# A change to a kernel

A Trainium2 kernel in Tile. Each change is traced through the code before it is run; then its result is given, and at the end why.

## The reference

~~~python
import numpy as np
import jax
import jax.numpy as jnp
def _softmax(x, axis=-1):
    return jax.nn.softmax(x, axis=axis)
def _gelu(x):
    return jax.nn.gelu(x, approximate=True)
def _silu(x):
    return jax.nn.silu(x)
def _sigmoid(x):
    return jax.nn.sigmoid(x)
def _layernorm(x, axis=-1, eps=1e-05):
    m = jnp.mean(x, axis=axis, keepdims=True)
    v = jnp.var(x, axis=axis, keepdims=True)
    return (x - m) / jnp.sqrt(v + eps)
def _scatter_add(tgt, idx, src, axis=0):
    return tgt.at[idx].add(src)
def _segment_sum(src, seg, n):
    return jax.ops.segment_sum(src, seg, n)
kernel_name = 'mk_hybrid_d1_jaxref_r4_d09ad8'
def setup_inputs(seed: int=0):
    np.random.seed(seed)
    _w = jnp.asarray
    def _L0_attn_a_setup():
        import jax, jax.numpy as jnp
        import numpy as np
        HEADS = 32
        key = jax.random.key(seed)
        ks = jax.random.split(key, 5)
        H = 1024
        B, S = (2, 512)
        w_scale = 1.0 / np.sqrt(H)
        return {'x': jax.random.normal(ks[0], (B, S, H), dtype=jnp.float32), 'attn_qkvw': jax.random.normal(ks[1], (H, 3 * H), dtype=jnp.float32) * w_scale, 'attn_qkvb': jax.random.normal(ks[2], (3 * H,), dtype=jnp.float32) * 0.02, 'attn_ow': jax.random.normal(ks[3], (H, H), dtype=jnp.float32) * w_scale, 'attn_ob': jax.random.normal(ks[4], (H,), dtype=jnp.float32) * 0.02}
    _L0_attn_a_in = _L0_attn_a_setup()
    def _L0_attn_b_setup():
        import jax, jax.numpy as jnp
        import numpy as np
        HDC_DIM = 1024
        N_HEADS = 4
        HEAD_DIM = HDC_DIM // N_HEADS
        def _ste_sign(w):
            alpha = jnp.mean(jnp.abs(w), axis=-1, keepdims=True)
            hard = alpha * jnp.sign(w)
            hard = jnp.where(hard == 0, alpha, hard)
            return jax.lax.stop_gradient(hard - w) + w
        key = jax.random.key(seed)
        kx, kq, kk, kv = jax.random.split(key, 4)
        B, T = (4, 512)
        x = jax.random.normal(kx, (B, T, HDC_DIM), dtype=jnp.float32)
        bv_q = jax.random.normal(kq, (N_HEADS, HEAD_DIM), dtype=jnp.float32) * 0.02
        bv_k = jax.random.normal(kk, (N_HEADS, HEAD_DIM), dtype=jnp.float32) * 0.02
        bv_v = jax.random.normal(kv, (N_HEADS, HEAD_DIM), dtype=jnp.float32) * 0.02
        return {'x': x, 'bv_q': bv_q, 'bv_k': bv_k, 'bv_v': bv_v}
    _L0_attn_b_in = _L0_attn_b_setup()
    def _L0_ffn_setup():
        import jax, jax.numpy as jnp
        import numpy as np
        IN_F = 1024
        OUT_F = 1024
        N_CLUSTERS = 64
        THRESHOLD = 0.01
        TEMPERATURE = 0.1
        BATCH, SEQ = (4, 512)
        key = jax.random.key(seed)
        k1, k2, k3, k4, k5 = jax.random.split(key, 5)
        s = 1.0 / np.sqrt(IN_F)
        return {'input': jax.random.normal(k1, (BATCH, SEQ, IN_F), dtype=jnp.float32), 'weight': jax.random.normal(k2, (OUT_F, IN_F), dtype=jnp.float32) * s, 'bias': jax.random.uniform(k3, (OUT_F,), dtype=jnp.float32, minval=-s, maxval=s), 'centroids': jax.random.normal(k4, (N_CLUSTERS, IN_F), dtype=jnp.float32) * s, 'assignments': jax.random.randint(k5, (OUT_F,), 0, N_CLUSTERS, dtype=jnp.int32)}
    _L0_ffn_in = _L0_ffn_setup()
    _d = {'L0_attn_a_x': _L0_attn_a_in['x'], 'L0_attn_a_attn_qkvw': _L0_attn_a_in['attn_qkvw'], 'L0_attn_a_attn_qkvb': _L0_attn_a_in['attn_qkvb'], 'L0_attn_a_attn_ow': _L0_attn_a_in['attn_ow'], 'L0_attn_a_attn_ob': _L0_attn_a_in['attn_ob'], 'L0_attn_b_bv_q': _L0_attn_b_in['bv_q'], 'L0_attn_b_bv_k': _L0_attn_b_in['bv_k'], 'L0_attn_b_bv_v': _L0_attn_b_in['bv_v'], 'L0_ffn_weight': _L0_ffn_in['weight'], 'L0_ffn_bias': _L0_ffn_in['bias'], 'L0_ffn_centroids': _L0_ffn_in['centroids'], 'L0_ffn_assignments': _L0_ffn_in['assignments']}
    _x0 = _d['L0_attn_a_x']
    _d['L0_attn_a_x'] = jax.random.normal(jax.random.fold_in(jax.random.key(seed), 1), (8, 512, 1024), dtype=_x0.dtype)
    del _x0
    return _d
def reference(L0_attn_a_x, L0_attn_a_attn_qkvw, L0_attn_a_attn_qkvb, L0_attn_a_attn_ow, L0_attn_a_attn_ob, L0_attn_b_bv_q, L0_attn_b_bv_k, L0_attn_b_bv_v, L0_ffn_weight, L0_ffn_bias, L0_ffn_centroids, L0_ffn_assignments):
    def _L0_attn_a_ref(x, attn_qkvw, attn_qkvb, attn_ow, attn_ob):
        import jax, jax.numpy as jnp
        import numpy as np
        HEADS = 32
        B, S, H = x.shape
        hd = H // HEADS
        scale = 1.0 / np.sqrt(hd)
        qkv = x @ attn_qkvw + attn_qkvb
        qkv = qkv.reshape(B, S, 3, HEADS, hd)
        q = jnp.transpose(qkv[:, :, 0], (0, 2, 1, 3))
        k = jnp.transpose(qkv[:, :, 1], (0, 2, 1, 3))
        v = jnp.transpose(qkv[:, :, 2], (0, 2, 1, 3))
        scores = jnp.einsum('bhqd,bhkd->bhqk', q, k) * scale
        probs = jax.nn.softmax(scores, axis=-1)
        ctx = jnp.einsum('bhqk,bhkd->bhqd', probs, v)
        ctx = jnp.transpose(ctx, (0, 2, 1, 3)).reshape(B, S, H)
        return ctx @ attn_ow + attn_ob
    def _L0_attn_b_ref(x, bv_q, bv_k, bv_v):
        import jax, jax.numpy as jnp
        import numpy as np
        HDC_DIM = 1024
        N_HEADS = 4
        HEAD_DIM = HDC_DIM // N_HEADS
        def _ste_sign(w):
            alpha = jnp.mean(jnp.abs(w), axis=-1, keepdims=True)
            hard = alpha * jnp.sign(w)
            hard = jnp.where(hard == 0, alpha, hard)
            return jax.lax.stop_gradient(hard - w) + w
        B, T, D = x.shape
        H, HD = (N_HEADS, HEAD_DIM)
        scale = HD ** (-0.5)
        q_bind = _ste_sign(bv_q)
        k_bind = _ste_sign(bv_k)
        v_bind = _ste_sign(bv_v)
        xh = x.reshape(B, T, H, HD)
        Q = xh * q_bind
        K = xh * k_bind
        V = xh * v_bind
        scores = jnp.einsum('bthd,bshd->bhts', Q, K) * scale
        causal = jnp.tril(jnp.ones((T, T), dtype=bool))
        attn = jnp.where(causal, jax.nn.sigmoid(scores * 4.0), 0.0)
        out = jnp.einsum('bhts,bshd->bthd', attn, V)
        return out.reshape(B, T, D)
    def _L0_ffn_ref(input, weight, bias, centroids, assignments):
        import jax, jax.numpy as jnp
        import numpy as np
        IN_F = 1024
        OUT_F = 1024
        N_CLUSTERS = 64
        THRESHOLD = 0.01
        TEMPERATURE = 0.1
        BATCH, SEQ = (4, 512)
        shape = input.shape
        x = input.reshape(-1, shape[-1])
        dots = jax.nn.softmax(x @ centroids.T / TEMPERATURE, axis=-1)
        hits = dots > THRESHOLD
        query_sel = jnp.any(hits, axis=1)
        cluster_sel = jnp.any(hits, axis=0)
        row_sel = cluster_sel[assignments]
        dense = x @ weight.T + bias
        out = jnp.where(query_sel[:, None] & row_sel[None, :], dense, jnp.zeros((), dense.dtype))
        return out.reshape(*shape[:-1], -1)
    x = L0_attn_a_x
    x = x + _L0_attn_a_ref(_layernorm(x, axis=-1), L0_attn_a_attn_qkvw, L0_attn_a_attn_qkvb, L0_attn_a_attn_ow, L0_attn_a_attn_ob)
    x = x + _L0_ffn_ref(_layernorm(x, axis=-1), L0_ffn_weight, L0_ffn_bias, L0_ffn_centroids, L0_ffn_assignments)
    x = x + _L0_attn_b_ref(_layernorm(x, axis=-1), L0_attn_b_bv_q, L0_attn_b_bv_k, L0_attn_b_bv_v)
    x = x + _L0_ffn_ref(_layernorm(x, axis=-1), L0_ffn_weight, L0_ffn_bias, L0_ffn_centroids, L0_ffn_assignments)
    return x
_drawn_inputs = setup_inputs
def setup_inputs(seed=0):
    import zlib
    import numpy as np
    out = dict(_drawn_inputs(seed))
    spreads = {}
    factors = {'L0_attn_b_bv_q': 64.0, 'L0_attn_b_bv_k': 64.0}
    for name, (base, spread) in spreads.items():
        noise = np.random.default_rng([zlib.crc32(name.encode()), seed]).standard_normal(out[name].shape)
        drawn = base * np.exp(spread * noise) if base else spread * noise
        out[name] = jnp.asarray(drawn.astype(out[name].dtype))
    for name, factor in factors.items():
        out[name] = (out[name] * factor).astype(out[name].dtype)
    return out
~~~

## The kernel

This version passes the check below.

~~~python
from contextlib import ExitStack
import numpy as np
import concourse.bass as bass
import concourse.tile as tile
from concourse import mybir
from concourse.bass import ts
from concourse.masks import make_identity
from concourse._compat import with_exitstack
F32 = mybir.dt.float32
I32 = mybir.dt.int32
AF = mybir.ActivationFunctionType
ALU = mybir.AluOpType
AX = mybir.AxisListType
PSUM = bass.MemoryType.PSUM
DRAM = bass.MemoryType.DRAM
P = 128
B, S, H = 8, 512, 1024
NT = B * S
NC = H // P
TPB = S // P
NTILE = NT // P
HEADS_A, HD_A = 32, 32
GH = P // HD_A
SCALE_A = 1.0 / float(np.sqrt(HD_A))
HEADS_B, HD_B = 4, 256
SIG_SCALE = 4.0 * HD_B ** -0.5
NCL = 64
THRESHOLD = 0.01
INV_TEMP = 1.0 / 0.1
EPS = 1e-5
class Consts:
    def __init__(self, nc, pool):
        self.ident = pool.tile([P, P], F32, name="ident")
        make_identity(nc, self.ident)
        self.eps = pool.tile([P, 1], F32, name="eps")
        nc.vector.memset(self.eps, EPS)
        self.ones = pool.tile([P, P], F32, name="ones")
        nc.vector.memset(self.ones, 1.0)
def layernorm(nc, pool, cst, tiles, outs):
    n = len(tiles)
    mv = pool.tile([P, n, 2], F32, tag="ln_mv", name="ln_mv")
    for i, x in enumerate(tiles):
        st = pool.tile([P, 2, 6], F32, tag="ln_st", name="ln_st")
        for j in range(2):
            nc.vector.bn_stats(st[:, j, :], x[:, ts(j, H // 2)])
        nc.vector.bn_aggr(mv[:, i, :], st)
    rstd = pool.tile([P, n], F32, tag="ln_rstd", name="ln_rstd")
    nc.scalar.activation(rstd, mv[:, :, 1], AF.Sqrt, bias=cst.eps)
    nc.vector.reciprocal(rstd, rstd)
    for i, (x, o) in enumerate(zip(tiles, outs)):
        nc.vector.tensor_scalar(o, x, mv[:, i, 0:1], rstd[:, i : i + 1], ALU.subtract, ALU.mult)
def transpose_rows(nc, psum, cst, src, dst):
    for half in range(2):
        tp = psum.tile([P, 4, P], F32, tag="tp", name="tp")
        for j in range(4):
            nc.tensor.transpose(tp[:, j, :], src[:, ts(half * 4 + j, P)], cst.ident)
        if half == 0:
            nc.vector.tensor_copy(dst[:, 0:4, :], tp)
        else:
            nc.scalar.copy(dst[:, 4:8, :], tp)
def softmax_attention(ctx, tc, cst, x, qkvw, qkvb, ow, ob, x1):
    nc = tc.nc
    ctx = ctx.enter_context(ExitStack())
    def sb(name, bufs):
        return ctx.enter_context(tc.tile_pool(name=name, bufs=bufs, reuse_waits="tile"))
    def ps(name, bufs):
        return ctx.enter_context(tc.tile_pool(name=name, bufs=bufs, space=PSUM, reuse_waits="tile"))
    fixed, big, wpool, xpool, small = sb("a_fixed", 1), sb("a_big", 2), sb("a_w", 2), sb("a_x", 3), sb("a_small", 6)
    qk, vp, pp, ptp = sb("a_qk", 2), sb("a_v", 2), sb("a_p", 6), sb("a_pt", 2)
    ps_s, ps_t, ps_m = ps("a_ps_s", 2), ps("a_ps_t", 2), ps("a_ps_m", 2)
    qkvb_s = fixed.tile([P, 3 * NC], F32, name="qkvb_s")
    nc.sync.dma_start(qkvb_s, qkvb)
    ow_s = fixed.tile([P, NC, H], F32, name="ow_s")
    ob_s = fixed.tile([P, H], F32, name="ob_s")
    w_view = qkvw.rearrange("(c p) n -> p c n", p=P)
    def load_norm(b):
        xT = big.tile([P, NC, S], F32, tag="xT", name=f"xT_{b}")
        for i in range(TPB):
            xt = xpool.tile([P, H], F32, tag="x", name=f"x_{b}_{i}")
            nc.sync.dma_start(xt, x[ts(b * TPB + i, P), :])
            layernorm(nc, small, cst, [xt], [xt])
            transpose_rows(nc, ps_t, cst, xt, xT[:, :, ts(i, P)])
        return xT
    def load_weights(g):
        ws = []
        for t in range(3):
            w = wpool.tile([P, NC, P], F32, tag=f"w{t}", name=f"w{t}_{g}")
            nc.sync.dma_start(w, w_view[:, :, ts(t * NC + g, P)])
            ws.append(w)
        return ws
    def project(g, ws, xT):
        outs = []
        for t in range(3):
            acc = ps_m.tile([P, S], F32, tag="mm", name="mm")
            for c in range(NC):
                nc.tensor.matmul(acc, ws[t][:, c, :], xT[:, c, :], start=(c == 0), stop=(c == NC - 1))
            bias = qkvb_s[:, t * NC + g : t * NC + g + 1]
            o = qk.tile([P, S], F32, tag=f"qkv{t}", name=f"qkv{t}")
            if t == 0:
                nc.vector.tensor_scalar(o, acc, bias, SCALE_A, ALU.add, ALU.mult)
            else:
                nc.scalar.activation(o, acc, AF.Identity, bias=bias)
            outs.append(o)
        tp = ps_t.tile([P, TPB, P], F32, tag="tp", name="tp")
        for k in range(TPB):
            nc.tensor.transpose(tp[:, k, :], outs[2][:, ts(k, P)], cst.ident)
        v = vp.tile([P, TPB, P], F32, tag="v", name="v")
        nc.vector.tensor_copy(v, tp)
        return outs[0], outs[1], v
    def attend(qT, kT, v, ctxT_g):
        for qt in range(TPB):
            scs = []
            for hp in range(GH // 2):
                sc = ps_s.tile([P, 2, S], F32, tag="sc", name="sc")
                for j in range(2):
                    rows = ts(hp * 2 + j, HD_A)
                    nc.tensor.matmul(sc[:, j, :], qT[rows, ts(qt, P)], kT[rows, :], start=True, stop=True)
                scs.append(sc)
            pT = ptp.tile([P, GH, TPB, P], F32, tag="pT", name="pT")
            for hp, sc in enumerate(scs):
                nmax = small.tile([P, 2], F32, tag="nmax", name="nmax")
                nc.vector.tensor_reduce(nmax, sc, AX.X, ALU.max, negate=True)
                den = small.tile([P, 2], F32, tag="den", name="den")
                probs = []
                for j in range(2):
                    p = pp.tile([P, S], F32, tag="p", name="p")
                    nc.scalar.activation(
                        p, sc[:, j, :], AF.Exp, bias=nmax[:, j : j + 1], accum_out=den[:, j : j + 1]
                    )
                    probs.append(p)
                nc.vector.reciprocal(den, den)
                for j, p in enumerate(probs):
                    nc.vector.tensor_scalar_mul(p, p, den[:, j : j + 1])
                    tp = ps_t.tile([P, TPB, P], F32, tag="tp", name="tp")
                    for k in range(TPB):
                        nc.tensor.transpose(tp[:, k, :], p[:, ts(k, P)], cst.ident)
                    if j == 0:
                        nc.vector.tensor_copy(pT[:, hp * 2 + j, :, :], tp)
                    else:
                        nc.scalar.copy(pT[:, hp * 2 + j, :, :], tp)
            av = ps_m.tile([P, P], F32, tag="mm", name="av")
            for k in range(TPB):
                for h in range(GH):
                    rows = ts(h, HD_A)
                    nc.tensor.matmul(
                        av[rows, :], v[:, k, rows], pT[:, h, k, :], start=(k == 0), stop=(k == TPB - 1)
                    )
            nc.scalar.copy(ctxT_g[:, ts(qt, P)], av)
    def project_out(b, ctxT):
        for i in range(TPB):
            xt = xpool.tile([P, H], F32, tag="x", name=f"r_{b}_{i}")
            nc.sync.dma_start(xt, x[ts(b * TPB + i, P), :])
            nc.gpsimd.tensor_tensor(xt, xt, ob_s, ALU.add)
            for half in range(2):
                acc = ps_m.tile([P, S], F32, tag="mm", name="mm")
                for c in range(NC):
                    nc.tensor.matmul(
                        acc, ctxT[:, c, ts(i, P)], ow_s[:, c, ts(half, S)], start=(c == 0), stop=(c == NC - 1)
                    )
                nc.vector.tensor_tensor(xt[:, ts(half, S)], acc, xt[:, ts(half, S)], ALU.add)
            nc.gpsimd.dma_start(x1[b][ts(i, P), :], xt)
    for pair in range(B // 2):
        bs = (2 * pair, 2 * pair + 1)
        xTs = [load_norm(b) for b in bs]
        ctxTs = [big.tile([P, NC, S], F32, tag="ctxT", name=f"ctxT_{b}") for b in bs]
        steps = [(g, j) for g in range(NC) for j in range(2)]
        ws, ahead = None, None
        for n in range(len(steps) + 1):
            now = ahead
            if n < len(steps):
                g, j = steps[n]
                if j == 0:
                    ws = load_weights(g)
                ahead = (g, j, project(g, ws, xTs[j]))
            if pair == 0 and n == 0:
                nc.sync.dma_start(ow_s, ow.rearrange("(c p) n -> p c n", p=P))
                nc.sync.dma_start(ob_s, ob.partition_broadcast(P))
            if now is not None:
                g, j, qkv = now
                attend(*qkv, ctxTs[j][:, g, :])
        for j, b in enumerate(bs):
            project_out(b, ctxTs[j])
class Ffn:
    def __init__(self, ctx, tc, cst, wT, bias, cT, assign):
        self.tc, self.cst, self.assign = tc, cst, assign
        nc = tc.nc
        pool = ctx.enter_context(tc.tile_pool(name="f_fixed", bufs=1, reuse_waits="tile"))
        self.cT = pool.tile([P, NC, NCL], F32, name="cT_s")
        nc.sync.dma_start(self.cT, cT.rearrange("(c p) n -> p c n", p=P))
        self.wT = pool.tile([P, NC, H], F32, name="wT_s")
        for c in range(NC):
            nc.sync.dma_start(self.wT[:, c, :], wT[ts(c, P), :])
        self.bias = pool.tile([P, H], F32, name="fb_s")
        nc.sync.dma_start(self.bias, bias.partition_broadcast(P))
        self.row_sel = pool.tile([P, H], F32, name="row_sel")
        self.query_sel = pool.tile([P, NTILE], F32, name="query_sel")
        self.hits = pool.tile([P, NCL], F32, name="hits")
    def run(self, x, dense_tile, dense_done):
        nc, cst = self.tc.nc, self.cst
        with ExitStack() as ctx:
            def sb(name, bufs):
                return ctx.enter_context(self.tc.tile_pool(name=name, bufs=bufs, reuse_waits="tile"))
            def ps(name, bufs):
                return ctx.enter_context(self.tc.tile_pool(name=name, bufs=bufs, space=PSUM, reuse_waits="tile"))
            xpool, tpool, small = sb("f_x", 3), sb("f_xT", 2), sb("f_small", 4)
            ps_t, ps_g, ps_d = ps("f_ps_t", 2), ps("f_ps_g", 2), ps("f_ps_d", 4)
            for t in range(NTILE):
                xt = xpool.tile([P, H], F32, tag="x", name=f"fx_{t}")
                nc.sync.dma_start(xt, x[t // TPB][ts(t % TPB, P), :])
                layernorm(nc, small, cst, [xt], [xt])
                xT = tpool.tile([P, NC, P], F32, tag="xT", name=f"fxT_{t}")
                transpose_rows(nc, ps_t, cst, xt, xT)
                logits = ps_g.tile([P, NCL], F32, tag="g", name="logits")
                for c in range(NC):
                    nc.tensor.matmul(logits, xT[:, c, :], self.cT[:, c, :], start=(c == 0), stop=(c == NC - 1))
                nmax = small.tile([P, 1], F32, tag="nmax", name="nmax")
                nc.vector.tensor_reduce(nmax, logits, AX.X, ALU.max)
                nc.vector.tensor_scalar_mul(nmax, nmax, -INV_TEMP)
                e = small.tile([P, NCL], F32, tag="e", name="e")
                den = small.tile([P, 1], F32, tag="den", name="den")
                nc.scalar.activation(e, logits, AF.Exp, bias=nmax, scale=INV_TEMP, accum_out=den)
                nc.vector.reciprocal(den, den)
                nc.vector.tensor_scalar(e, e, den, THRESHOLD, ALU.mult, ALU.is_gt)
                nc.vector.tensor_reduce(self.query_sel[:, t : t + 1], e, AX.X, ALU.max)
                if t == 0:
                    nc.vector.tensor_copy(self.hits, e)
                else:
                    nc.vector.tensor_max(self.hits, self.hits, e)
                d = dense_tile(t)
                for half in range(2):
                    cols = ts(half, S)
                    acc = ps_d.tile([P, S], F32, tag="d", name="acc")
                    for c in range(NC):
                        nc.tensor.matmul(acc, xT[:, c, :], self.wT[:, c, cols], start=(c == 0), stop=(c == NC - 1))
                    nc.vector.tensor_tensor(d[:, cols], acc, self.bias[:, cols], ALU.add)
                dense_done(t, d)
            self._rows(xpool, small, ps_g, ps_d)
    def _rows(self, pool, small, ps_g, ps_d):
        nc = self.tc.nc
        cluster = small.tile([NCL, 1], I32, tag="iota", name="cluster")
        nc.gpsimd.iota(cluster, pattern=[[0, 1]], base=0, channel_multiplier=1)
        cluster_f = small.tile([NCL, 1], F32, tag="iota_f", name="cluster_f")
        nc.vector.tensor_copy(cluster_f, cluster)
        assign = pool.tile([NCL, H], I32, tag="x", name="assign")
        nc.sync.dma_start(assign, self.assign.partition_broadcast(NCL))
        one_hot = pool.tile([NCL, H], F32, tag="x", name="one_hot")
        nc.vector.tensor_copy(one_hot, assign)
        nc.vector.tensor_scalar(one_hot, one_hot, cluster_f, None, ALU.is_equal)
        count = ps_g.tile([NCL, P], F32, tag="g", name="count")
        nc.tensor.matmul(count, self.hits, self.cst.ones, start=True, stop=True)
        cluster_sel = small.tile([NCL, P], F32, tag="e", name="cluster_sel")
        nc.vector.tensor_scalar(cluster_sel, count, 0.0, None, ALU.is_gt)
        for half in range(2):
            acc = ps_d.tile([P, S], F32, tag="d", name="acc")
            nc.tensor.matmul(acc, cluster_sel, one_hot[:, ts(half, S)], start=True, stop=True)
            nc.vector.tensor_copy(self.row_sel[:, ts(half, S)], acc)
    def gate(self, t, d, x):
        nc = self.tc.nc
        nc.vector.scalar_tensor_tensor(d, d, self.query_sel[:, t : t + 1], self.row_sel, ALU.mult, ALU.mult)
        nc.gpsimd.tensor_tensor(x, x, d, ALU.add)
def ste_sign(nc, pool, w, n, name):
    parts = w.shape[0]
    alpha = pool.tile([parts, n], F32, name=f"alpha_{name}")
    nc.vector.tensor_reduce(alpha, w, AX.X, ALU.add, apply_absolute_value=True)
    nc.vector.tensor_scalar_mul(alpha, alpha, 1.0 / HD_B)
    hard = pool.tile([parts, n, HD_B], F32, name=f"hard_{name}")
    nc.vector.tensor_scalar(hard, w, 0.0, 2.0, ALU.is_ge, ALU.mult)
    for h in range(n):
        nc.vector.tensor_scalar(hard[:, h, :], hard[:, h, :], -1.0, alpha[:, h : h + 1], ALU.add, ALU.mult)
    nc.vector.tensor_tensor(hard, hard, w, ALU.subtract)
    nc.vector.tensor_tensor(hard, hard, w, ALU.add)
    return hard
def bindings(tc, cst, pool, bv_q, bv_k, bv_v):
    nc = tc.nc
    qk_bind = pool.tile([P, NC], F32, name="qk_bind")
    v_bind = pool.tile([P, HEADS_B, HD_B], F32, name="v_bind")
    with ExitStack() as ctx:
        prep = ctx.enter_context(tc.tile_pool(name="prep", bufs=1, reuse_waits="tile"))
        psum = ctx.enter_context(tc.tile_pool(name="prep_ps", bufs=2, space=PSUM, reuse_waits="tile"))
        binds = []
        for name, src in (("q", bv_q), ("k", bv_k)):
            w = prep.tile([HEADS_B, 1, HD_B], F32, name=f"w_{name}")
            nc.sync.dma_start(w[:, 0, :], src)
            binds.append(ste_sign(nc, prep, w, 1, name))
        qkb = prep.tile([HEADS_B, HD_B], F32, name="qkb")
        nc.vector.tensor_tensor(qkb, binds[0][:, 0, :], binds[1][:, 0, :], ALU.mult)
        for j in range(2):
            tp = psum.tile([P, HEADS_B], F32, tag="tp", name="tp")
            nc.tensor.transpose(tp, qkb[:, ts(j, P)], cst.ident[:HEADS_B, :HEADS_B])
            nc.vector.tensor_copy(qk_bind.rearrange("p (h j) -> p h j", j=2)[:, :, j], tp)
        w = prep.tile([P, HEADS_B, HD_B], F32, name="w_v")
        nc.sync.dma_start(w.rearrange("p h d -> p (h d)"), bv_v.rearrange("h d -> (h d)").partition_broadcast(P))
        nc.vector.tensor_copy(v_bind, ste_sign(nc, prep, w, HEADS_B, "v"))
    return qk_bind, v_bind.rearrange("p h d -> p (h d)")
def sigmoid_attention(ctx, tc, cst, ffn, x1, dense, qk_bind, v_bind, x3):
    nc = tc.nc
    ctx = ctx.enter_context(ExitStack())
    def sb(name, bufs):
        return ctx.enter_context(tc.tile_pool(name=name, bufs=bufs, reuse_waits="tile"))
    def ps(name, bufs):
        return ctx.enter_context(tc.tile_pool(name=name, bufs=bufs, space=PSUM, reuse_waits="tile"))
    big, kpool, apool, dpool, lpool, small = (
        sb("c_big", 2), sb("c_k", 1), sb("c_a", 3), sb("c_d", 2), sb("c_l", 2), sb("c_small", 4)
    )
    ps_t, ps_s, ps_o = ps("c_ps_t", 2), ps("c_ps_s", 3), ps("c_ps_o", 2)
    for b in range(B):
        x2 = big.tile([P, TPB, H], F32, tag="x2", name=f"x2_{b}")
        xT = big.tile([P, NC, S], F32, tag="xT", name=f"cxT_{b}")
        v = big.tile([P, TPB, H], F32, tag="v", name=f"cv_{b}")
        for i in range(TPB):
            t = b * TPB + i
            nc.sync.dma_start(x2[:, i, :], x1[b][ts(i, P), :])
            d = dpool.tile([P, H], F32, tag="d", name=f"d_{t}")
            nc.sync.dma_start(d, dense[b][ts(i, P), :])
            ffn.gate(t, d, x2[:, i, :])
            xn = lpool.tile([P, H], F32, tag="xn", name=f"xn_{t}")
            layernorm(nc, small, cst, [x2[:, i, :]], [xn])
            transpose_rows(nc, ps_t, cst, xn, xT[:, :, ts(i, P)])
            nc.gpsimd.tensor_tensor(v[:, i, :], xn, v_bind, ALU.mult)
        kT = kpool.tile([P, NC, S], F32, tag="kT", name=f"kT_{b}")
        for c in range(NC):
            nc.scalar.activation(kT[:, c, :], xT[:, c, :], AF.Copy, scale=qk_bind[:, c : c + 1])
        for hp in range(HEADS_B // 2):
            ats = []
            for h in (2 * hp, 2 * hp + 1):
                at = apool.tile([P, TPB, S], F32, tag="at", name=f"at_{b}_{h}")
                for i in range(TPB):
                    n = S - i * P
                    sc = ps_s.tile([P, S], F32, tag="sc", name="sc")
                    for c in range(2):
                        nc.tensor.matmul(
                            sc[:, :n], kT[:, 2 * h + c, ts(i, P)], xT[:, 2 * h + c, i * P :],
                            start=(c == 0), stop=(c == 1),
                        )
                    nc.scalar.activation(at[:, i, i * P :], sc[:, :n], AF.Sigmoid, scale=SIG_SCALE)
                    nc.gpsimd.affine_select(
                        out=at[:, i, ts(i, P)], in_=at[:, i, ts(i, P)], pattern=[[1, P]],
                        compare_op=ALU.is_ge, fill=0.0, base=0, channel_multiplier=-1,
                    )
                ats.append(at)
            cols = ts(hp, 2 * HD_B)
            for j in range(TPB):
                acc = ps_o.tile([P, 2, HD_B], F32, tag="o", name="acc")
                for k, at in enumerate(ats):
                    for i in range(j + 1):
                        nc.tensor.matmul(
                            acc[:, k, :], at[:, i, ts(j, P)], v[:, i, ts(2 * hp + k, HD_B)],
                            start=(i == 0), stop=(i == j),
                        )
                nc.vector.tensor_tensor(
                    x2[:, j, cols], acc.rearrange("p k d -> p (k d)"), x2[:, j, cols], ALU.add
                )
        for i in range(TPB):
            nc.gpsimd.dma_start(x3[b][ts(i, P), :], x2[:, i, :])
@with_exitstack
def block_kernel(ctx, tc, x, qkvw, qkvb, ow, ob, bv_q, bv_k, bv_v, wT, fbias, cT, assign, out):
    nc = tc.nc
    const = ctx.enter_context(tc.tile_pool(name="const", bufs=1))
    dram = ctx.enter_context(tc.tile_pool(name="dram", bufs=1, space=DRAM))
    cst = Consts(nc, const)
    qk_bind, v_bind = bindings(tc, cst, const, bv_q, bv_k, bv_v)
    x1 = [dram.tile([S, H], F32, name=f"x1_{b}") for b in range(B)]
    dense = [dram.tile([S, H], F32, name=f"dense_{b}") for b in range(B)]
    x3 = [dram.tile([S, H], F32, name=f"x3_{b}") for b in range(B)]
    with ExitStack() as stage:
        softmax_attention(stage, tc, cst, x, qkvw, qkvb, ow, ob, x1)
    ffn = Ffn(ctx, tc, cst, wT, fbias, cT, assign)
    with tc.tile_pool(name="b_dense", bufs=3, reuse_waits="tile") as dpool:
        ffn.run(
            x1,
            lambda t: dpool.tile([P, H], F32, tag="d", name=f"bd_{t}"),
            lambda t, d: nc.gpsimd.dma_start(dense[t // TPB][ts(t % TPB, P), :], d),
        )
    with ExitStack() as stage:
        sigmoid_attention(stage, tc, cst, ffn, x1, dense, qk_bind, v_bind, x3)
    with tc.tile_pool(name="d_dense", bufs=1, reuse_waits="tile") as dpool:
        kept = [dpool.tile([P, H], F32, tag=f"d{t}", name=f"dd_{t}") for t in range(NTILE)]
        ffn.run(x3, lambda t: kept[t], lambda t, d: None)
        with tc.tile_pool(name="d_x", bufs=4, reuse_waits="tile") as xpool:
            for t in range(NTILE):
                xt = xpool.tile([P, H], F32, tag="x", name=f"dx_{t}")
                nc.sync.dma_start(xt, x3[t // TPB][ts(t % TPB, P), :])
                ffn.gate(t, kept[t], xt)
                nc.scalar.dma_start(out[ts(t, P), :], xt)
def kernel(**inputs):
    import concourse.bacc as bacc
    from concourse.bass_utils import run_bass_kernel_spmd
    a = {k: np.asarray(v) for k, v in inputs.items()}
    arrays = {
        "x": a["L0_attn_a_x"].reshape(NT, H),
        "qkvw": a["L0_attn_a_attn_qkvw"],
        "qkvb": a["L0_attn_a_attn_qkvb"].reshape(3 * NC, P).T,
        "ow": a["L0_attn_a_attn_ow"],
        "ob": a["L0_attn_a_attn_ob"],
        "bv_q": a["L0_attn_b_bv_q"],
        "bv_k": a["L0_attn_b_bv_k"],
        "bv_v": a["L0_attn_b_bv_v"],
        "wT": a["L0_ffn_weight"].T,
        "fbias": a["L0_ffn_bias"],
        "cT": a["L0_ffn_centroids"].T,
        "assign": a["L0_ffn_assignments"],
    }
    arrays = {f"in_{k}": np.ascontiguousarray(v) for k, v in arrays.items()}
    nc = bacc.Bacc("TRN2", target_bir_lowering=False, num_devices=1)
    args = [
        nc.dram_tensor(k, v.shape, mybir.dt.from_np(v.dtype), kind="ExternalInput").ap() for k, v in arrays.items()
    ]
    args.append(nc.dram_tensor("out_x", (NT, H), F32, kind="ExternalOutput").ap())
    with tile.TileContext(nc) as tc:
        block_kernel(tc, *args)
    r = run_bass_kernel_spmd(nc, [arrays], core_ids=[0])
    return r.results[0]["out_x"].reshape(B, S, H)
~~~

## The check

Each version is built for the chip and then run in the instruction-level simulator with its race detector on. The run must end, and the outputs must be finite and agree with the reference within bounds. A version can fail by a data race, a semaphore race, a deadlock, NaN or inf, wrong values, a read of memory that it has not written, or a refusal by the build. The simulator fills memory that was never written with NaN and refuses most reads of bytes that still belong to an earlier tile. Tile gives a tile its slot at its first write; tiles of one tag take their slots in the order in which the code first writes them, while other ready work may be reordered; a deadlock over slots is found when the kernel is built. The race detector takes semaphore waits and drains, with what follows from them, as order. Queue order serves between TensorE's matmuls and transposes, except in the row-tile case below; on another engine it does not order a compute instruction's write after an earlier compute instruction's read, whatever the distance. It also counts as data races, when nothing orders them, two engines on one PSUM bank and 32-partition quadrant, reads included; two matmuls from different row tiles of one tiling mode into one bank and quadrant; and two Pool instructions in which different Q7 cores both read or both write the same 16 partitions, the cores being counted from each operand's start partition. A wait on an engine's compute instruction covers its earlier compute instructions. Most reads of SBUF or PSUM bytes last written under another tensor's name are refused, padding included.

## Change 1, to the kernel above

~~~diff
--- before.py
+++ after.py
@@ -1,4 +1,6 @@
+from collections import deque
 from contextlib import ExitStack
+from functools import partial
 import numpy as np
 import concourse.bass as bass
 import concourse.tile as tile
@@ -7,6 +9,7 @@
 from concourse.masks import make_identity
 from concourse._compat import with_exitstack
 F32 = mybir.dt.float32
+BF16 = mybir.dt.bfloat16
 I32 = mybir.dt.int32
 AF = mybir.ActivationFunctionType
 ALU = mybir.AluOpType
@@ -58,128 +61,270 @@
             nc.vector.tensor_copy(dst[:, 0:4, :], tp)
         else:
             nc.scalar.copy(dst[:, 4:8, :], tp)
-def softmax_attention(ctx, tc, cst, x, qkvw, qkvb, ow, ob, x1):
+class Filler:
+    def __init__(self):
+        self.queue, self.done = deque(), set()
+    def add(self, pieces, mark=None):
+        self.queue.extend(pieces)
+        if mark is not None:
+            self.queue.append((0.0, mark))
+    def _run_one(self):
+        weight, what = self.queue.popleft()
+        if callable(what):
+            what()
+        else:
+            self.done.add(what)
+        return weight
+    def total(self):
+        return sum(w for w, _ in self.queue)
+    def take(self, budget):
+        while self.queue and budget > 1e-6:
+            budget -= self._run_one()
+    def until(self, mark):
+        while mark not in self.done:
+            self._run_one()
+def softmax_attention(ctx, tc, cst, x, qkvw, qkvb, vb, ow, ob, x1):
     nc = tc.nc
     ctx = ctx.enter_context(ExitStack())
     def sb(name, bufs):
         return ctx.enter_context(tc.tile_pool(name=name, bufs=bufs, reuse_waits="tile"))
     def ps(name, bufs):
         return ctx.enter_context(tc.tile_pool(name=name, bufs=bufs, space=PSUM, reuse_waits="tile"))
-    fixed, big, wpool, xpool, small = sb("a_fixed", 1), sb("a_big", 2), sb("a_w", 2), sb("a_x", 3), sb("a_small", 6)
-    qk, vp, pp, ptp = sb("a_qk", 2), sb("a_v", 2), sb("a_p", 6), sb("a_pt", 2)
-    ps_s, ps_t, ps_m = ps("a_ps_s", 2), ps("a_ps_t", 2), ps("a_ps_m", 2)
+    fixed, big, wpool, xpool, rpool = sb("a_fixed", 1), sb("a_big", 2), sb("a_w", 2), sb("a_x", 4), sb("a_r", 2)
+    small, qkpool, vpool, ptp, tmp = sb("a_small", 4), sb("a_qk", 3), sb("a_v", 3), sb("a_pt", 2), sb("a_tmp", 2)
+    ps_s, ps_a, ps_m = ps("a_ps_s", 1), ps("a_ps_a", 1), ps("a_ps_m", 2)
     qkvb_s = fixed.tile([P, 3 * NC], F32, name="qkvb_s")
     nc.sync.dma_start(qkvb_s, qkvb)
+    vb_s = fixed.tile([P, H], F32, name="vb_s")
     ow_s = fixed.tile([P, NC, H], F32, name="ow_s")
     ob_s = fixed.tile([P, H], F32, name="ob_s")
+    ident_h = fixed.tile([P, P], BF16, name="ident_h")
+    nc.vector.tensor_copy(ident_h, cst.ident)
+    ones_h = fixed.tile([P, P], BF16, name="ones_h")
+    nc.vector.memset(ones_h, 1.0)
+    parts = [fixed.tile([P, TPB, GH, HD_A], BF16, name=f"parts_{i}") for i in range(2)]
+    for t in parts:
+        nc.vector.memset(t, 0.0)
     w_view = qkvw.rearrange("(c p) n -> p c n", p=P)
-    def load_norm(b):
-        xT = big.tile([P, NC, S], F32, tag="xT", name=f"xT_{b}")
-        for i in range(TPB):
-            xt = xpool.tile([P, H], F32, tag="x", name=f"x_{b}_{i}")
-            nc.sync.dma_start(xt, x[ts(b * TPB + i, P), :])
-            layernorm(nc, small, cst, [xt], [xt])
-            transpose_rows(nc, ps_t, cst, xt, xT[:, :, ts(i, P)])
-        return xT
-    def load_weights(g):
+    xTs, ctxTs, state = {}, {}, {}
+    filler = Filler()
+    def norm_tasks(b):
+        xTs[b] = big.tile([P, NC, S], F32, tag="xT", name=f"xT_{b}")
+        tiles = [xpool.tile([P, H], F32, tag="x", name=f"x_{b}_{i}") for i in range(TPB)]
+        st = {}
+        def load():
+            for i, t in enumerate(tiles):
+                nc.sync.dma_start(t, x[ts(b * TPB + i, P), :])
+        def stats(i):
+            if i == 0:
+                st["mv"] = small.tile([P, TPB, 2], F32, tag="ln_mv", name="ln_mv")
+            part = small.tile([P, 2, 6], F32, tag="ln_st", name="ln_st")
+            for j in range(2):
+                nc.vector.bn_stats(part[:, j, :], tiles[i][:, ts(j, H // 2)])
+            nc.vector.bn_aggr(st["mv"][:, i, :], part)
+        def root():
+            st["rstd"] = small.tile([P, TPB], F32, tag="ln_rstd", name="ln_rstd")
+            nc.scalar.activation(st["rstd"], st["mv"][:, :, 1], AF.Sqrt, bias=cst.eps)
+            nc.vector.reciprocal(st["rstd"], st["rstd"])
+        def scale(i):
+            nc.vector.tensor_scalar(
+                tiles[i], tiles[i], st["mv"][:, i, 0:1], st["rstd"][:, i : i + 1], ALU.subtract, ALU.mult
+            )
+        def half(i, k):
+            def go():
+                tp = ps_m.tile([P, 4, P], F32, tag="mm", name="tp")
+                for j in range(4):
+                    nc.tensor.transpose(tp[:, j, :], tiles[i][:, ts(k * 4 + j, P)], cst.ident)
+                dst = xTs[b][:, ts(k, 4), ts(i, P)]
+                if k == 0:
+                    nc.vector.tensor_copy(dst, tp)
+                else:
+                    nc.scalar.copy(dst, tp)
+            return go
+        side = [load] + [partial(stats, i) for i in range(TPB)] + [root] + [partial(scale, i) for i in range(TPB)]
+        return side, [(0.45, half(i, k)) for i in range(TPB) for k in range(2)]
+    def load_weights(n):
+        g = n % NC
         ws = []
         for t in range(3):
-            w = wpool.tile([P, NC, P], F32, tag=f"w{t}", name=f"w{t}_{g}")
+            w = wpool.tile([P, NC, P], F32, tag=f"w{t}", name=f"w{t}_{n}")
             nc.sync.dma_start(w, w_view[:, :, ts(t * NC + g, P)])
             ws.append(w)
-        return ws
-    def project(g, ws, xT):
-        outs = []
-        for t in range(3):
-            acc = ps_m.tile([P, S], F32, tag="mm", name="mm")
-            for c in range(NC):
-                nc.tensor.matmul(acc, ws[t][:, c, :], xT[:, c, :], start=(c == 0), stop=(c == NC - 1))
-            bias = qkvb_s[:, t * NC + g : t * NC + g + 1]
-            o = qk.tile([P, S], F32, tag=f"qkv{t}", name=f"qkv{t}")
-            if t == 0:
-                nc.vector.tensor_scalar(o, acc, bias, SCALE_A, ALU.add, ALU.mult)
-            else:
-                nc.scalar.activation(o, acc, AF.Identity, bias=bias)
-            outs.append(o)
-        tp = ps_t.tile([P, TPB, P], F32, tag="tp", name="tp")
-        for k in range(TPB):
-            nc.tensor.transpose(tp[:, k, :], outs[2][:, ts(k, P)], cst.ident)
-        v = vp.tile([P, TPB, P], F32, tag="v", name="v")
-        nc.vector.tensor_copy(v, tp)
-        return outs[0], outs[1], v
-    def attend(qT, kT, v, ctxT_g):
+        state[n] = {"w": ws}
+    def project_pieces(n):
+        b, g = divmod(n, NC)
+        st, pieces = state[n], []
+        def qk(t, c):
+            def go():
+                if c == 0:
+                    st["acc"] = ps_m.tile([P, S], F32, tag="mm", name="mm")
+                nc.tensor.matmul(st["acc"], st["w"][t][:, c, :], xTs[b][:, c, :], start=(c == 0), stop=(c == NC - 1))
+                if c == NC - 1:
+                    bias = qkvb_s[:, t * NC + g : t * NC + g + 1]
+                    o = qkpool.tile([P, S], F32, tag=f"qk{t}", name=f"qk{t}_{n}")
+                    if t == 0:
+                        nc.vector.tensor_scalar(o, st["acc"], bias, SCALE_A, ALU.add, ALU.mult)
+                    else:
+                        nc.scalar.activation(o, st["acc"], AF.Identity, bias=bias)
+                    st["q" if t == 0 else "k"] = o
+            return go
+        def v(i, half):
+            def go():
+                if i == 0 and half == 0:
+                    st["acc"] = ps_m.tile([P, TPB, P], F32, tag="mm", name="mm")
+                for c in range(half * 4, half * 4 + 4):
+                    nc.tensor.matmul(
+                        st["acc"][:, i, :], xTs[b][:, c, ts(i, P)], st["w"][2][:, c, :],
+                        start=(c == 0), stop=(c == NC - 1),
+                    )
+                if i == TPB - 1 and half == 1:
+                    o = vpool.tile([P, TPB, P], F32, tag="v", name=f"v_{n}")
+                    bias = vb_s[:, ts(g, P)].unsqueeze(1).to_broadcast([P, TPB, P])
+                    nc.vector.tensor_tensor(o, st["acc"], bias, ALU.add)
+                    st["v"] = o
+            return go
+        for t in range(2):
+            pieces += [(0.86, qk(t, c)) for c in range(NC)]
+        pieces += [(0.87, v(i, half)) for i in range(TPB) for half in range(2)]
+        return pieces
+    def out_pieces(b, k):
+        i, half = divmod(k, 2)
+        st = {}
+        def mm(c):
+            def go():
+                if c == 0:
+                    if half == 0:
+                        st["r"] = rpool.tile([P, H], F32, tag="r", name=f"r_{b}_{i}")
+                        nc.sync.dma_start(st["r"], x[ts(b * TPB + i, P), :])
+                        nc.gpsimd.tensor_tensor(st["r"], st["r"], ob_s, ALU.add)
+                        state[("r", b, i)] = st["r"]
+                    st["acc"] = ps_m.tile([P, S], F32, tag="mm", name="mm")
+                nc.tensor.matmul(
+                    st["acc"], ctxTs[b][:, c, ts(i, P)], ow_s[:, c, ts(half, S)], start=(c == 0), stop=(c == NC - 1)
+                )
+                if c == NC - 1:
+                    r = state[("r", b, i)]
+                    nc.vector.tensor_tensor(r[:, ts(half, S)], st["acc"], r[:, ts(half, S)], ALU.add)
+                    if half == 1:
+                        nc.gpsimd.dma_start(x1[b][ts(i, P), :], state.pop(("r", b, i)))
+            return go
+        return [(0.86, mm(c)) for c in range(NC)]
+    def rows_step(n, qt):
+        st = state[n]
+        if qt == 0:
+            st["nmax"] = small.tile([P, TPB, GH], F32, tag="nmax", name=f"nmax_{n}")
+        sc = ps_s.tile([P, GH, S], F32, tag="sc", name="sc")
+        for h in range(GH):
+            rows = ts(h, HD_A)
+            nc.tensor.matmul(sc[:, h, :], st["q"][rows, ts(qt, P)], st["k"][rows, :], start=True, stop=True)
+        nc.vector.tensor_reduce(st["nmax"][:, qt, :], sc, AX.X, ALU.max, negate=True)
+    def split_max(n):
+        st = state[n]
+        part, rest = parts[n % 2], small.tile([P, TPB, GH], F32, tag="rest", name="rest")
+        nc.vector.tensor_copy(part[:, :, :, 0], st["nmax"])
+        nc.vector.tensor_tensor(rest, st["nmax"], part[:, :, :, 0], ALU.subtract)
+        nc.vector.tensor_copy(part[:, :, :, 1], rest)
+        nc.vector.tensor_tensor(rest, rest, part[:, :, :, 1], ALU.subtract)
+        nc.vector.tensor_copy(part[:, :, :, 2], rest)
+    def turn_max(n):
+        st = state[n]
+        tp = ps_m.tile([P, TPB, P], BF16, tag="mm", name="tpm")
         for qt in range(TPB):
-            scs = []
-            for hp in range(GH // 2):
-                sc = ps_s.tile([P, 2, S], F32, tag="sc", name="sc")
-                for j in range(2):
-                    rows = ts(hp * 2 + j, HD_A)
-                    nc.tensor.matmul(sc[:, j, :], qT[rows, ts(qt, P)], kT[rows, :], start=True, stop=True)
-                scs.append(sc)
-            pT = ptp.tile([P, GH, TPB, P], F32, tag="pT", name="pT")
-            for hp, sc in enumerate(scs):
-                nmax = small.tile([P, 2], F32, tag="nmax", name="nmax")
-                nc.vector.tensor_reduce(nmax, sc, AX.X, ALU.max, negate=True)
-                den = small.tile([P, 2], F32, tag="den", name="den")
-                probs = []
-                for j in range(2):
-                    p = pp.tile([P, S], F32, tag="p", name="p")
-                    nc.scalar.activation(
-                        p, sc[:, j, :], AF.Exp, bias=nmax[:, j : j + 1], accum_out=den[:, j : j + 1]
-                    )
-                    probs.append(p)
-                nc.vector.reciprocal(den, den)
-                for j, p in enumerate(probs):
-                    nc.vector.tensor_scalar_mul(p, p, den[:, j : j + 1])
-                    tp = ps_t.tile([P, TPB, P], F32, tag="tp", name="tp")
-                    for k in range(TPB):
-                        nc.tensor.transpose(tp[:, k, :], p[:, ts(k, P)], cst.ident)
-                    if j == 0:
-                        nc.vector.tensor_copy(pT[:, hp * 2 + j, :, :], tp)
-                    else:
-                        nc.scalar.copy(pT[:, hp * 2 + j, :, :], tp)
-            av = ps_m.tile([P, P], F32, tag="mm", name="av")
-            for k in range(TPB):
-                for h in range(GH):
-                    rows = ts(h, HD_A)
-                    nc.tensor.matmul(
-                        av[rows, :], v[:, k, rows], pT[:, h, k, :], start=(k == 0), stop=(k == TPB - 1)
-                    )
-            nc.scalar.copy(ctxT_g[:, ts(qt, P)], av)
-    def project_out(b, ctxT):
-        for i in range(TPB):
-            xt = xpool.tile([P, H], F32, tag="x", name=f"r_{b}_{i}")
-            nc.sync.dma_start(xt, x[ts(b * TPB + i, P), :])
-            nc.gpsimd.tensor_tensor(xt, xt, ob_s, ALU.add)
-            for half in range(2):
-                acc = ps_m.tile([P, S], F32, tag="mm", name="mm")
-                for c in range(NC):
-                    nc.tensor.matmul(
-                        acc, ctxT[:, c, ts(i, P)], ow_s[:, c, ts(half, S)], start=(c == 0), stop=(c == NC - 1)
-                    )
-                nc.vector.tensor_tensor(xt[:, ts(half, S)], acc, xt[:, ts(half, S)], ALU.add)
-            nc.gpsimd.dma_start(x1[b][ts(i, P), :], xt)
-    for pair in range(B // 2):
-        bs = (2 * pair, 2 * pair + 1)
-        xTs = [load_norm(b) for b in bs]
-        ctxTs = [big.tile([P, NC, S], F32, tag="ctxT", name=f"ctxT_{b}") for b in bs]
-        steps = [(g, j) for g in range(NC) for j in range(2)]
-        ws, ahead = None, None
-        for n in range(len(steps) + 1):
-            now = ahead
-            if n < len(steps):
-                g, j = steps[n]
-                if j == 0:
-                    ws = load_weights(g)
-                ahead = (g, j, project(g, ws, xTs[j]))
-            if pair == 0 and n == 0:
+            nc.tensor.transpose(tp[:, qt, :], parts[n % 2][:, qt, :, :].rearrange("p h c -> p (h c)"), ident_h)
+        st["shift"] = small.tile([P, S], BF16, tag="shift", name=f"shift_{n}")
+        nc.scalar.copy(st["shift"], tp.rearrange("p t q -> p (t q)"))
+    def keys_step(n, kt):
+        st = state[n]
+        sc = ps_s.tile([P, GH, S], F32, tag="sc", name="sc")
+        for h in range(GH):
+            rows = ts(h, HD_A)
+            nc.tensor.matmul(sc[:, h, :], st["k"][rows, ts(kt, P)], st["q"][rows, :], start=True, stop=False)
+        for h in range(GH):
+            rows = ts(h, HD_A)
+            nc.tensor.matmul(sc[:, h, :], ones_h[rows, :], st["shift"][rows, :], start=False, stop=True)
+        pT = ptp.tile([P, GH, S], F32, tag="pT", name=f"pT_{n}_{kt}")
+        nc.scalar.activation(pT, sc, AF.Exp)
+        st["pT", kt] = pT
+    def values_step(n, kt):
+        st = state[n]
+        if kt == 0:
+            st["av"] = ps_a.tile([P, S], F32, tag="av", name="av")
+            st["den"] = ps_a.tile([P, S], F32, tag="den", name="den")
+        pT, ends = st.pop(("pT", kt)), dict(start=(kt == 0), stop=(kt == TPB - 1))
+        for h in range(GH):
+            rows = ts(h, HD_A)
+            nc.tensor.matmul(st["av"][rows, :], st["v"][:, kt, rows], pT[:, h, :], **ends)
+        for h in range(GH):
+            nc.tensor.matmul(st["den"][ts(h, HD_A), :], cst.ones[:, :HD_A], pT[:, h, :], **ends)
+    def normalize(n):
+        b, g = divmod(n, NC)
+        if g == 0:
+            ctxTs[b] = big.tile([P, NC, S], F32, tag="ctxT", name=f"ctxT_{b}")
+        st = state.pop(n)
+        rden = tmp.tile([P, S], F32, tag="rden", name="rden")
+        nc.vector.reciprocal(rden, st["den"])
+        nc.vector.tensor_tensor(ctxTs[b][:, g, :], st["av"], rden, ALU.mult)
+    units = B * NC
+    side = deque()
+    def between(share):
+        if side:
+            side.popleft()()
+        filler.take(share)
+    with tc.manual_schedule():
+        load_weights(0)
+        tasks, pieces = norm_tasks(0)
+        for task in tasks + [piece for _, piece in pieces]:
+            task()
+        nc.sync.dma_start(vb_s, vb.partition_broadcast(P))
+        load_weights(1)
+        for n in range(2):
+            for _, piece in project_pieces(n):
+                piece()
+            if n == 0:
                 nc.sync.dma_start(ow_s, ow.rearrange("(c p) n -> p c n", p=P))
                 nc.sync.dma_start(ob_s, ob.partition_broadcast(P))
-            if now is not None:
-                g, j, qkv = now
-                attend(*qkv, ctxTs[j][:, g, :])
-        for j, b in enumerate(bs):
-            project_out(b, ctxTs[j])
+            load_weights(n + 2)
+        for n in range(-1, units):
+            b, g = divmod(n, NC)
+            ahead = n + 2
+            if n >= 0 and ahead + 1 < units:
+                load_weights(ahead + 1)
+            if n >= 0 and b + 1 < B:
+                if g == 1:
+                    tasks, turns = norm_tasks(b + 1)
+                    side.extend(tasks)
+                if g == 4:
+                    filler.add(turns)
+            if n >= 0 and ahead < units:
+                filler.add(project_pieces(ahead), mark=ahead)
+            m = n - 1
+            if m >= NC:
+                filler.add(out_pieces(m // NC - 1, m % NC))
+            share = filler.total() / 8
+            for i in range(TPB):
+                if n + 1 < units:
+                    rows_step(n + 1, i)
+                if i == 0 and n >= 1:
+                    values_step(n - 1, TPB - 1)
+                    normalize(n - 1)
+                between(share)
+                if n >= 0:
+                    keys_step(n, i)
+                    if i > 0:
+                        values_step(n, i - 1)
+                if i == TPB - 1 and n + 1 < units:
+                    split_max(n + 1)
+                between(share)
+            if ahead < units and n >= 0:
+                filler.until(ahead)
+            if n + 1 < units:
+                turn_max(n + 1)
+        values_step(units - 1, TPB - 1)
+        normalize(units - 1)
+        filler.take(1e9)
+        for k in range(NC):
+            for _, piece in out_pieces(B - 1, k):
+                piece()
 class Ffn:
     def __init__(self, ctx, tc, cst, wT, bias, cT, assign):
         self.tc, self.cst, self.assign = tc, cst, assign
@@ -353,7 +498,7 @@
         for i in range(TPB):
             nc.gpsimd.dma_start(x3[b][ts(i, P), :], x2[:, i, :])
 @with_exitstack
-def block_kernel(ctx, tc, x, qkvw, qkvb, ow, ob, bv_q, bv_k, bv_v, wT, fbias, cT, assign, out):
+def block_kernel(ctx, tc, x, qkvw, qkvb, vb, ow, ob, bv_q, bv_k, bv_v, wT, fbias, cT, assign, out):
     nc = tc.nc
     const = ctx.enter_context(tc.tile_pool(name="const", bufs=1))
     dram = ctx.enter_context(tc.tile_pool(name="dram", bufs=1, space=DRAM))
@@ -363,7 +508,7 @@
     dense = [dram.tile([S, H], F32, name=f"dense_{b}") for b in range(B)]
     x3 = [dram.tile([S, H], F32, name=f"x3_{b}") for b in range(B)]
     with ExitStack() as stage:
-        softmax_attention(stage, tc, cst, x, qkvw, qkvb, ow, ob, x1)
+        softmax_attention(stage, tc, cst, x, qkvw, qkvb, vb, ow, ob, x1)
     ffn = Ffn(ctx, tc, cst, wT, fbias, cT, assign)
     with tc.tile_pool(name="b_dense", bufs=3, reuse_waits="tile") as dpool:
         ffn.run(
@@ -390,6 +535,7 @@
         "x": a["L0_attn_a_x"].reshape(NT, H),
         "qkvw": a["L0_attn_a_attn_qkvw"],
         "qkvb": a["L0_attn_a_attn_qkvb"].reshape(3 * NC, P).T,
+        "vb": a["L0_attn_a_attn_qkvb"][2 * H :],
         "ow": a["L0_attn_a_attn_ow"],
         "ob": a["L0_attn_a_attn_ob"],
         "bv_q": a["L0_attn_b_bv_q"],
~~~

### Trace

1. The diff in order.
   - Imports and `BF16`.
   - `Filler`: a queue of weighted pieces with marks.
   - Pools of `softmax_attention`: `ps_s` and `ps_a` with one buffer, `ps_m` with two; new `a_r`, `a_tmp`, `vb_s`, `ident_h`, `ones_h`, and two `parts`.
   - `norm_tasks`: tags `x` (4), `xT` (2), PSUM `mm`.
   - `load_weights(n)`: tags `w0` to `w2` (2), and `state[n]`.
   - `project_pieces` and `out_pieces`: PSUM `mm`, tags `qk0`, `qk1`, `v`, `r`.
   - `rows_step`, `split_max`, `turn_max`, `keys_step`, `values_step`, `normalize`: scores in both orientations, with the row maximum added through a bf16 matmul.
   - The driver under `tc.manual_schedule()`.
   - `vb` passed through `block_kernel` and `kernel`.

2. PSUM space. `sc` is [128,4,512] fp32, four banks. `av` and `den` take one each, and `mm` takes two. The total is 8 of 8, so it fits.

3. SBUF in bytes per partition.
   - Fixed: 96+4096+32768+4096+256+256+2048 = 43616.
   - Big 65536, weights 24576, x 16384, r 8192.
   - Small: (32+64+32+64+64+1024)×4 = 5120.
   - qk 12288, v 6144, pT 16384, tmp 4096. The stage sums to 202336.
   - Constants: 512+32+512+32+4096 = 5184.
   - Total 207520. The SBUF page of the Trainium skill gives about 208 KiB usable, so about 5,300 remain.

4. Do row tiles share a bank? In `rows_step` and `keys_step`, row tile h writes `sc[:, h, :]`, which is bank h alone. The bf16 matmul with `start=False` uses the same rows h and bank h, and adds onto bits set by that bank's own start. In `values_step` all contractions cover 128 rows and each h writes its own quadrant, in separate banks for `av` and `den`. No two row tiles meet in a bank.

5. Is the shift right? `parts` holds [q, qt, h, c], with c = 0..2 written and the remainder zeroed by memset. The transpose gives row h*32+c, so `ones_h[rows, :]` sums three bf16 parts of the negated maximum for head h and query q. The transpose takes bf16 input, identity and output, with even contiguous runs of 128. `split_max` reads `nmax` after all four `rows_step` calls. The values hold up.

6. The v accumulator keeps four groups in one bank. Group i runs all eight c before group i+1 starts, so clearing the bits hurts no open sum. `normalize` has one PSUM input per instruction. These operands are legal.

7. Slots under program order.
   - `qk` at iteration n: n, n+1 and the newly written n+2 are live, three of three.
   - `v_{n+3}` is written in iteration n+1 after `values_step(n, 3)`.
   - `pT` i+1 follows `values_step` i-1.
   - `av` of n+1 is written at i=1, after `normalize(n)` at i=0.
   - `xT_{b+1}` starts at g=4, after `xT_{b-1}` was last used in iteration 8b-3.
   - `mm`: `turn_max` opens one tile beside at most one open accumulator.
   None of these waits on a later instruction.

8. Weights at the start. The calls are 0 and 1, then `load_weights(n + 2)` gives 2 and 3. At loop n=0, `load_weights(ahead + 1)` is again 3. Can this second load get a slot of two? w_2 is unread and holds one. The first w_3 has no reader and can be released after its DMA. The Tile description says that slots come from a free pool, so the duplicate can take the dead tile's slot. A strictly rotating choice would wait on w_2, whose readers come later; the printed lines do not show that choice. This is a possible deadlock, not a shown one. Later trips load n+3 when only w_{n+2} is unread.

9. Does the filler empty? `share` is total/8 and `take` runs eight times, each consuming at least its share to within 1e-6 or emptying the queue. Nothing of positive weight remains at the end of an iteration, and `until` pops a trailing mark. Norm tasks number 10, popped over g=1 and g=2, before the turns at g=4. Dependencies by Python state are met: `state[2]` gets q in iteration 0 and is read by `rows_step(2)` in iteration 1.

10. Is every output piece issued? The lines are `m = n - 1`, `if m >= NC`, `filler.add(out_pieces(m // NC - 1, m % NC))`.
    - First: n=9, m=8, giving `out_pieces(0, 0)`. `ctxT_0` was finished by `normalize(7)` in iteration 8.
    - Middle: n=16, m=15, giving `(0, 7)`; `ctxT_2` is first written at n=17, so its slot is free.
    - Late: n=57, m=56, giving `(6, 0)`.
    - Last: `range(-1, units)` ends at n=63, so m=62, giving `(6, 6)`.
    The piece `(6, 7)` needs m=63, hence n=64, which does not occur.

11. Does the tail supply it? After the loop come `values_step(63, 3)`, `normalize(63)`, `filler.take(1e9)` and `out_pieces(B - 1, k)` for k=0..7. B-1 is 7, so these are all batch 7. The filler only holds what was added, and `(6, 7)` never was.

12. What is lost? `divmod(7, 2)` is i=3, half=1. Only half 1 executes `nc.gpsimd.dma_start(x1[b][ts(i, P), :], state.pop(...))`. Rows 384 to 511 of `x1_6` are therefore never written by any instruction. `state[("r", 6, 3)]` just stays behind, and its tile's last access is the half 0 add, so no wait hangs on it.

13. Who reads those rows? `ffn.run` at t = 6*4+3 = 27 does `nc.sync.dma_start(xt, x[t // TPB][ts(t % TPB, P), :])`, reading `x1_6` rows 384 to 511. `sigmoid_attention` reads them again at b=6, i=3. The memory is unwritten, thus NaN in the simulator, and would pass through layernorm into the hits and the output.

14. Weighing. The missing `out_pieces(6, 7)` is certain on every schedule. Its first effect is a DMA read of never-written DRAM in the first FFN pass; NaN in the output is the consequence. The duplicate weight load is only a possible build deadlock. The forecast is a failure by a read of unwritten memory, with NaN as the nearest alternative label.

Verdict before the run: it reads memory that it has not written, or goes out of bounds (chance of passing: 3 in 100).

### Result

The version produced NaN or inf.

~~~text
NonfiniteError: x1_6_127 has 131072 nan elements, 100%
~~~

## Trying a fix

Steps 10 to 13 found this fault. `x1_6` in the message is batch 6, and 131072 is 128×1024, the rows 384 to 511 that `out_pieces(6, 7)` alone stores; 127 is likely an instance number. A repair must issue that piece once, after `(6, 6)`.

~~~diff
--- before.py
+++ after.py
@@ -322,4 +322,5 @@
         values_step(units - 1, TPB - 1)
         normalize(units - 1)
+        filler.add(out_pieces(B - 2, NC - 1))
         filler.take(1e9)
         for k in range(NC):
~~~

The loop issues m = 8 to 62, 55 of the 56 sets for batches 0 to 6; the added set is the missing one. `state[("r", 6, 3)]` and `ctxT_6` are still live, and `mm` and `r` keep two buffers, so no space is added. The store of `r_6_3` precedes batch 7's pieces. The remaining risk is a race or a wrong value that the NaN stop hid; the traced shift and bank use make that unlikely. Chance of passing: 90 in 100.

The patched version passed the check.

The run confirms that this one line was enough in the simulator; the patched version was not run on a chip. The patch cures the fault: the missing half is now computed and stored. It gives up no part of the change. Running the same set directly between `filler.take(1e9)` and the loop for batch 7 would serve as well. The duplicate load of step 8 remains.

## Why change 1 failed

The rule that decides the case comes from the check: memory that was never written holds NaN, so an omitted store shows at its first reader. Before the change, `project_out(b, ctxTs[j])` ran for every batch of each pair, and its loops over `TPB` and both halves ended in a store for each tile. No piece lagged past the end of a loop.

A chip would be harmed too: by the code, these rows would hold whatever DRAM held, and feed the output.

The trace in hindsight. The cause and the unwritten read were forecast correctly; the run labels it NaN, which step 14 ranked as the nearest alternative. Steps 10 to 12 decided it, and step 13 named the read at t=27. Step 13 goes too far where it lets NaN pass into the hits: `ALU.is_gt` turns each element of `e` into the result of a comparison before `hits` takes it. Had the run not stopped at the read of `x1_6`, the NaN would have reached the output through `x1` and the dense product, not as NaN in the hits. The sums of step 3 hold when recounted.

Step 8 left a possible deadlock open from the second `load_weights(3)`. The failing version was built and ran as far as the NaN, and the patched version, which keeps that load, passed, so the deadlock did not occur.

To carry over. When a loop over whole stages becomes a lagged software pipeline, list the last index each delayed stage reaches and match it against the tail, so that no piece is left out, whether it computes a result or stores one.
